# Input-quantisation maximum derived from the residual stream's row extremes, with FFN weight transposes and the second layer norm rescheduled across PE, ACT and DVE

A Trainium2 kernel in raw Bass, reviewed for correctness before it was run.

## The reference

~~~python
import numpy as np
import jax
import jax.numpy as jnp
def _softmax(x, axis=-1):
    return jax.nn.softmax(x, axis=axis)
def _gelu(x):
    return jax.nn.gelu(x, approximate=True)
def _silu(x):
    return jax.nn.silu(x)
def _sigmoid(x):
    return jax.nn.sigmoid(x)
def _layernorm(x, axis=-1, eps=1e-05):
    m = jnp.mean(x, axis=axis, keepdims=True)
    v = jnp.var(x, axis=axis, keepdims=True)
    return (x - m) / jnp.sqrt(v + eps)
def _scatter_add(tgt, idx, src, axis=0):
    return tgt.at[idx].add(src)
def _segment_sum(src, seg, n):
    return jax.ops.segment_sum(src, seg, n)
kernel_name = 'mk_vit_tower_d1_tok_img1024_r4_b172aa'
def setup_inputs(seed: int=0):
    np.random.seed(seed)
    _w = jnp.asarray
    def _rec_inputs():
        import jax
        import jax.numpy as jnp
        _rk = jax.random.key(seed)
        x = -0.000392918 + 0.999932 * jax.random.normal(jax.random.fold_in(_rk, 1), (8, 256, 256, 1), jnp.float32)
        return x
    x = _rec_inputs()
    def _L0_tok_setup():
        import jax, jax.numpy as jnp
        import numpy as np
        INV_SQRT2 = 0.7071067811865476
        LEVEL = 3
        def _split(x, axis):
            ax = axis % x.ndim
            sl0 = [slice(None)] * x.ndim
            sl0[ax] = slice(0, None, 2)
            sl1 = [slice(None)] * x.ndim
            sl1[ax] = slice(1, None, 2)
            x0, x1 = (x[tuple(sl0)], x[tuple(sl1)])
            return ((x0 + x1) * INV_SQRT2, (x0 - x1) * INV_SQRT2)
        def _merge(lo, hi, axis):
            ax = axis % lo.ndim
            e = (lo + hi) * INV_SQRT2
            o = (lo - hi) * INV_SQRT2
            s = jnp.stack([e, o], axis=ax + 1)
            shape = list(lo.shape)
            shape[ax] *= 2
            return s.reshape(shape)
        def _dwt2(x):
            lo, hi = _split(x, -1)
            a, h = _split(lo, -2)
            v, d = _split(hi, -2)
            return (a, h, v, d)
        def _idwt2(a, h, v, d):
            lo = _merge(a, h, -2)
            hi = _merge(v, d, -2)
            return _merge(lo, hi, -1)
        key = jax.random.key(seed)
        ks = jax.random.split(key, 8)
        B, H, W = (16, 256, 256)
        x = jax.random.normal(ks[0], (B, H, W, 1), dtype=jnp.float32)
        na = H // 8 * (W // 8)
        n2 = H // 4 * (W // 4)
        n1 = H // 2 * (W // 2)
        scale = 0.02
        Wa = jax.random.normal(ks[1], (na, 1), dtype=jnp.float32) * scale
        ba = jnp.zeros((1,), jnp.float32)
        Wd1 = jax.random.normal(ks[2], (3 * na, 3), dtype=jnp.float32) * scale
        bd1 = jnp.zeros((3,), jnp.float32)
        Wd2 = jax.random.normal(ks[3], (3 * n2, 3), dtype=jnp.float32) * scale
        bd2 = jnp.zeros((3,), jnp.float32)
        Wd3 = jax.random.normal(ks[4], (3 * n1, 3), dtype=jnp.float32) * scale
        bd3 = jnp.zeros((3,), jnp.float32)
        return {'x': x, 'Wa': Wa, 'ba': ba, 'Wd1': Wd1, 'bd1': bd1, 'Wd2': Wd2, 'bd2': bd2, 'Wd3': Wd3, 'bd3': bd3}
    _L0_tok_all = _L0_tok_setup()
    _L0_tok_in = {k: v for k, v in _L0_tok_all.items() if k in ('Wa', 'ba', 'Wd1', 'bd1', 'Wd2', 'bd2', 'Wd3', 'bd3')}
    del _L0_tok_all
    def _L0_attn_setup():
        import jax, jax.numpy as jnp
        import numpy as np
        D_MODEL = 256
        D_HIDDEN = 64
        key = jax.random.key(seed)
        ks = jax.random.split(key, 10)
        B, T = (4, 1024)
        s = lambda fan_in: 1.0 / np.sqrt(fan_in)
        return {'x': jax.random.normal(ks[0], (B, T, D_MODEL), dtype=jnp.float32), 'A': jnp.log(jnp.arange(1, D_HIDDEN + 1, dtype=jnp.float32)), 'Wb': jax.random.uniform(ks[1], (D_MODEL, D_HIDDEN), jnp.float32, -s(D_MODEL), s(D_MODEL)), 'bb': jax.random.uniform(ks[2], (D_HIDDEN,), jnp.float32, -s(D_MODEL), s(D_MODEL)), 'Wc': jax.random.uniform(ks[3], (D_HIDDEN, D_MODEL), jnp.float32, -s(D_HIDDEN), s(D_HIDDEN)), 'bc': jax.random.uniform(ks[4], (D_MODEL,), jnp.float32, -s(D_HIDDEN), s(D_HIDDEN)), 'Wd': jax.random.uniform(ks[5], (D_MODEL, D_MODEL), jnp.float32, -s(D_MODEL), s(D_MODEL)), 'bd': jax.random.uniform(ks[6], (D_MODEL,), jnp.float32, -s(D_MODEL), s(D_MODEL)), 'Wdelta': jax.random.uniform(ks[7], (D_MODEL, D_HIDDEN), jnp.float32, -s(D_MODEL), s(D_MODEL)), 'bdelta': jax.random.uniform(ks[8], (D_HIDDEN,), jnp.float32, -s(D_MODEL), s(D_MODEL))}
    _L0_attn_all = _L0_attn_setup()
    _L0_attn_in = {k: v for k, v in _L0_attn_all.items() if k in ('A', 'Wb', 'bb', 'Wc', 'bc', 'Wd', 'bd', 'Wdelta', 'bdelta')}
    del _L0_attn_all
    def _L0_ffn_setup():
        import jax, jax.numpy as jnp
        import numpy as np
        QMAX = 127.0
        def _ste_round(v):
            return v + jax.lax.stop_gradient(jnp.round(v) - v)
        def _act_fake_quant(x, clip_factor):
            scale = jax.nn.sigmoid(clip_factor) * jnp.max(jnp.abs(x)) / QMAX
            return jnp.clip(_ste_round(x / scale), -QMAX - 1.0, QMAX) * scale
        def _weight_fake_quant(w):
            scale = jnp.max(jnp.abs(w), axis=1, keepdims=True) / QMAX
            return jnp.clip(_ste_round(w / scale), -QMAX - 1.0, QMAX) * scale
        key = jax.random.key(seed)
        k1, k2, k3, k4 = jax.random.split(key, 4)
        B, S, H, I = (8, 2048, 256, 704)
        return {'x': jax.random.normal(k1, (B, S, H), dtype=jnp.float32), 'clip_x': jnp.full((1,), 4.0, dtype=jnp.float32), 'clip_down': jnp.full((1,), 4.0, dtype=jnp.float32), 'w_gate': jax.random.normal(k2, (I, H), dtype=jnp.float32) * 0.02, 'w_up': jax.random.normal(k3, (I, H), dtype=jnp.float32) * 0.02, 'w_down': jax.random.normal(k4, (H, I), dtype=jnp.float32) * 0.02}
    _L0_ffn_all = _L0_ffn_setup()
    _L0_ffn_in = {k: v for k, v in _L0_ffn_all.items() if k in ('clip_x', 'clip_down', 'w_gate', 'w_up', 'w_down')}
    del _L0_ffn_all
    return {'x': x, 'L0_tok_Wa': _L0_tok_in['Wa'], 'L0_tok_ba': _L0_tok_in['ba'], 'L0_tok_Wd1': _L0_tok_in['Wd1'], 'L0_tok_bd1': _L0_tok_in['bd1'], 'L0_tok_Wd2': _L0_tok_in['Wd2'], 'L0_tok_bd2': _L0_tok_in['bd2'], 'L0_tok_Wd3': _L0_tok_in['Wd3'], 'L0_tok_bd3': _L0_tok_in['bd3'], 'L0_attn_A': _L0_attn_in['A'], 'L0_attn_Wb': _L0_attn_in['Wb'], 'L0_attn_bb': _L0_attn_in['bb'], 'L0_attn_Wc': _L0_attn_in['Wc'], 'L0_attn_bc': _L0_attn_in['bc'], 'L0_attn_Wd': _L0_attn_in['Wd'], 'L0_attn_bd': _L0_attn_in['bd'], 'L0_attn_Wdelta': _L0_attn_in['Wdelta'], 'L0_attn_bdelta': _L0_attn_in['bdelta'], 'L0_ffn_clip_x': _L0_ffn_in['clip_x'], 'L0_ffn_clip_down': _L0_ffn_in['clip_down'], 'L0_ffn_w_gate': _L0_ffn_in['w_gate'], 'L0_ffn_w_up': _L0_ffn_in['w_up'], 'L0_ffn_w_down': _L0_ffn_in['w_down']}
def reference(x, L0_tok_Wa, L0_tok_ba, L0_tok_Wd1, L0_tok_bd1, L0_tok_Wd2, L0_tok_bd2, L0_tok_Wd3, L0_tok_bd3, L0_attn_A, L0_attn_Wb, L0_attn_bb, L0_attn_Wc, L0_attn_bc, L0_attn_Wd, L0_attn_bd, L0_attn_Wdelta, L0_attn_bdelta, L0_ffn_clip_x, L0_ffn_clip_down, L0_ffn_w_gate, L0_ffn_w_up, L0_ffn_w_down):
    import jax
    import jax.numpy as jnp
    def _L0_tok_ref(x, Wa, ba, Wd1, bd1, Wd2, bd2, Wd3, bd3):
        import jax, jax.numpy as jnp
        import numpy as np
        INV_SQRT2 = 0.7071067811865476
        LEVEL = 3
        def _split(x, axis):
            ax = axis % x.ndim
            sl0 = [slice(None)] * x.ndim
            sl0[ax] = slice(0, None, 2)
            sl1 = [slice(None)] * x.ndim
            sl1[ax] = slice(1, None, 2)
            x0, x1 = (x[tuple(sl0)], x[tuple(sl1)])
            return ((x0 + x1) * INV_SQRT2, (x0 - x1) * INV_SQRT2)
        def _merge(lo, hi, axis):
            ax = axis % lo.ndim
            e = (lo + hi) * INV_SQRT2
            o = (lo - hi) * INV_SQRT2
            s = jnp.stack([e, o], axis=ax + 1)
            shape = list(lo.shape)
            shape[ax] *= 2
            return s.reshape(shape)
        def _dwt2(x):
            lo, hi = _split(x, -1)
            a, h = _split(lo, -2)
            v, d = _split(hi, -2)
            return (a, h, v, d)
        def _idwt2(a, h, v, d):
            lo = _merge(a, h, -2)
            hi = _merge(v, d, -2)
            return _merge(lo, hi, -1)
        img = x[..., 0]
        B = img.shape[0]
        details = []
        cur = img
        for _ in range(LEVEL):
            cur, h, v, d = _dwt2(cur)
            details.append((h, v, d))
        aw = jax.nn.sigmoid(cur.reshape(B, -1) @ Wa + ba)
        rec = cur * aw[:, :, None]
        det_params = [(Wd1, bd1), (Wd2, bd2), (Wd3, bd3)]
        for (h, v, d), (Wd, bd) in zip(reversed(details), det_params):
            flat = jnp.stack([h, v, d], axis=1).reshape(B, -1)
            w = jax.nn.softmax(flat @ Wd + bd, axis=-1)
            rec = _idwt2(rec, h * w[:, 0, None, None], v * w[:, 1, None, None], d * w[:, 2, None, None])
        return rec
    def _L0_attn_ref(x, A, Wb, bb, Wc, bc, Wd, bd, Wdelta, bdelta):
        import jax, jax.numpy as jnp
        import numpy as np
        D_MODEL = 256
        D_HIDDEN = 64
        delta = jax.nn.softplus(jnp.einsum('btc,ch->bth', x, Wdelta) + bdelta)
        A_log = -jax.nn.softplus(A)
        A_bar_log = delta * A_log
        B_bar = delta * (jnp.einsum('btc,ch->bth', x, Wb) + bb)
        A_log_cum = jnp.clip(jnp.cumsum(A_bar_log, axis=1), -20.0, 20.0)
        A_log_cum_shifted = jnp.concatenate([jnp.zeros_like(A_log_cum[:, :1, :]), A_log_cum[:, :-1, :]], axis=1)
        B_shift = B_bar * jnp.exp(-A_log_cum_shifted)
        h = jnp.exp(A_log_cum) * jnp.cumsum(B_shift, axis=1)
        out = jnp.einsum('bth,hc->btc', h, Wc) + bc + jnp.einsum('btc,cd->btd', x, Wd) + bd
        return out
    def _L0_ffn_ref(x, clip_x, clip_down, w_gate, w_up, w_down):
        import jax, jax.numpy as jnp
        import numpy as np
        QMAX = 127.0
        def _ste_round(v):
            return v + jax.lax.stop_gradient(jnp.round(v) - v)
        def _act_fake_quant(x, clip_factor):
            scale = jax.nn.sigmoid(clip_factor) * jnp.max(jnp.abs(x)) / QMAX
            return jnp.clip(_ste_round(x / scale), -QMAX - 1.0, QMAX) * scale
        def _weight_fake_quant(w):
            scale = jnp.max(jnp.abs(w), axis=1, keepdims=True) / QMAX
            return jnp.clip(_ste_round(w / scale), -QMAX - 1.0, QMAX) * scale
        xq = _act_fake_quant(x, clip_x[0])
        gate = jnp.einsum('bsh,ih->bsi', xq, _weight_fake_quant(w_gate))
        up = jnp.einsum('bsh,ih->bsi', xq, _weight_fake_quant(w_up))
        h = _act_fake_quant(jax.nn.silu(gate) * up, clip_down[0])
        return jnp.einsum('bsi,hi->bsh', h, _weight_fake_quant(w_down))
    h = _L0_tok_ref(x, L0_tok_Wa, L0_tok_ba, L0_tok_Wd1, L0_tok_bd1, L0_tok_Wd2, L0_tok_bd2, L0_tok_Wd3, L0_tok_bd3)
    h = h + _L0_attn_ref(_layernorm(h, axis=-1), L0_attn_A, L0_attn_Wb, L0_attn_bb, L0_attn_Wc, L0_attn_bc, L0_attn_Wd, L0_attn_bd, L0_attn_Wdelta, L0_attn_bdelta)
    h = h + _L0_ffn_ref(_layernorm(h, axis=-1), L0_ffn_clip_x, L0_ffn_clip_down, L0_ffn_w_gate, L0_ffn_w_up, L0_ffn_w_down)
    return h
_drawn_inputs = setup_inputs
def setup_inputs(seed=0):
    import zlib
    import numpy as np
    out = dict(_drawn_inputs(seed))
    spreads = {'L0_tok_bd1': (0.0, 0.8), 'L0_tok_bd2': (0.0, 0.8), 'L0_tok_bd3': (0.0, 0.8)}
    factors = {'L0_attn_bc': 3.079,
     'L0_attn_bd': 5.923,
     'L0_ffn_w_gate': 8.0,
     'L0_ffn_w_up': 7.888,
     'L0_ffn_w_down': 8.0}
    for name, (base, spread) in spreads.items():
        noise = np.random.default_rng([zlib.crc32(name.encode()), seed]).standard_normal(out[name].shape)
        drawn = base * np.exp(spread * noise) if base else spread * noise
        out[name] = jnp.asarray(drawn.astype(out[name].dtype))
    for name, factor in factors.items():
        out[name] = (out[name] * factor).astype(out[name].dtype)
    return out
~~~

## The kernel before

This version passed the check below.

Parts that the change does not touch are left out, as marked.

~~~python
from contextlib import ExitStack
import concourse.bass as bass
from concourse import mybir
def build_tower(nc, x, dot_weights, mixer_weights, channel_params, row_params, gate_rows, up_rows, down_rows, out):
    fp32, bf16, i16 = mybir.dt.float32, mybir.dt.bfloat16, mybir.dt.int16
    ALU, ACT, AX = mybir.AluOpType, mybir.ActivationFunctionType, mybir.AxisListType
    P = 128
    IMAGES, T, C, _ = x.shape
    HALVES = 2
    B = IMAGES // HALVES
    S = P // B
    R = T // S
    CH = C // P
    HID = P // 2
    INTER = down_rows.shape[2] - HID
    NT = INTER // P
    REST = INTER - NT * P
    TILES = NT + 1
    BLK = 512
    NBLK = HALVES * P * R // BLK
    TPB = BLK // P
    PAIR = B // 2 * T
    QMAX = 127.0
    EPS = 1e-5
    NW = 10
    A_, V_, H_, D_ = range(4)
    REF_ORDER = (H_, V_, D_)
    with ExitStack() as ctx:
        def sb(name, shape, dt=fp32):
            return ctx.enter_context(nc.sbuf_tensor(name, shape, dt))
        def sem(name):
            return ctx.enter_context(nc.semaphore(name))
# ... lines 33 to 63 left out
        FIRST_LOADS = tuple(slice(r, r + R // 4) for r in range(0, R, R // 4))
# ... lines 65 to 121 left out
        winv = sb("winv", [P, 3, TILES])
        wg_i = raw.take([P, TILES, C], i16, 2)
        wu_i = raw.take([P, TILES, C], i16, 2)
        wdn_i = raw.take([P, CH, TILES * P], i16, 2)
        wg_q = wg_f[:, 0:TILES // 2, :].rearrange("p t c -> p (t c)").bitcast(bf16).rearrange("p (t c) -> p t c", t=TILES)
        wu_q = wu_f[:, 0:TILES // 2, :].rearrange("p t c -> p (t c)").bitcast(bf16).rearrange("p (t c) -> p t c", t=TILES)
        wdn_q = wdn_f[:, 0:CH // 2, :].rearrange("p a i -> p (a i)").bitcast(bf16).rearrange("p (a i) -> p a i", a=CH)
        wqT = sb("wqT", [P, 36, P], bf16)
        diag = sb("diag", [P, CH, P])
        dn_row = sb("dn_row", [P, C])
        out_row = sb("out_row", [P, C])
        sig = sb("sig", [P, 3, 2])
        xmax = sb("xmax", [P, 4])
        xtop = sb("xtop", [P, 1])
        gmax1 = sb("gmax1", [P, 1])
        xscale = sb("xscale", [P, 1])
        xinv = sb("xinv", [P, 1])
        gscale = sb("gscale", [P, 2, TILES])
        state_mem.clear()
        xq_i = state_mem.take([P, HALVES, R, C], i16, 2)
        xq = state_mem.take([P, HALVES, R, C], bf16, 2)
        xqT = state_mem.take([P, NBLK, CH, BLK], bf16, 2)
        NU = NBLK * NT + NBLK // 2
        SIL, UPS = 5, 2
        silu = state_mem.take([P, SIL, BLK])
        early.clear()
        act = early.take([P, NU, BLK])
        amax = sb("amax", [P, NU // 2])
        atop = sb("atop", [P, 1])
        amax1 = sb("amax1", [P, 1])
        ascale = sb("ascale", [P, 1])
        ainv = sb("ainv", [P, 1])
        raw.clear()
        act_i = raw.take([P, NU, BLK], i16, 2)
        up_s = raw.take([P, UPS, BLK])
        middle.clear()
        act_q = middle.take([P, NU, BLK], bf16, 2)
        WARM_NORM, WARM_PROJECT, WARM_FFN, WARM_DOWN, WARM_SCALE = 10, 4, 14, 16, 3
        NPAIR = HALVES * R // 2
        state_mem.clear()
        scaled = state_mem.take([P, 4, 2 * C])
        early.clear()
        res = early.take([P, NPAIR, 2 * C])
        bank = [ctx.enter_context(nc.psum_tensor(f"bank{n}", [P, 512], fp32)) for n in range(8)]
        OWN = [4, 0]
        def own(half, k):
            return bank[OWN[half] + k]
        def xq_bank(k, c):
            n = 6 + c if k == 0 else 6 + (k + 1) % 2
            at = 0 if k == 0 else c * BLK
# ... lines 172 to 187 left out
        var_ready, rstd_ready, nmr_ready = sem("var_ready"), sem("rstd_ready"), sem("nmr_ready")
        xn_ready, xn_late_ready, xnT_psum, xnT_ready = sem("xn_ready"), sem("xn_late_ready"), sem("xnT_psum"), sem("xnT_ready")
        proj_done, relu_ready, sp_ready = sem("proj_done"), sem("relu_ready"), sem("sp_ready")
        delta_ready, rate_ready, bbar_ready = sem("delta_ready"), sem("rate_ready"), sem("bbar_ready")
        alog_ready, edn_ready, eup_ready, hT_ready = sem("alog_ready"), sem("edn_ready"), sem("eup_ready"), sem("hT_ready")
        mix_done, mix_added = sem("mix_done"), sem("mix_added")
        bias_in, biased = sem("bias_in"), sem("biased")
        acol_parts, acol_ready = sem("acol_parts"), sem("acol_ready")
        winv_ready, wi_ready, wq_ready = sem("winv_ready"), sem("wi_ready"), sem("wq_ready")
        wqT_psum, wqT_ready = sem("wqT_psum"), sem("wqT_ready")
        diag_ready, dn_psum = sem("diag_ready"), sem("dn_psum")
        clip_e = sem("clip_e")
        xmax_ready, xinv_ready = sem("xmax_ready"), sem("xinv_ready")
        xtop_ready, xtops_psum = sem("xtop_ready"), sem("xtops_psum")
        atop_ready, atops_psum = sem("atop_ready"), sem("atops_psum")
        xqi_ready, gscale_ready = sem("xqi_ready"), sem("gscale_ready")
        xq_ready, xqT_psum, xqT_ready = sem("xq_ready"), sem("xqT_psum"), sem("xqT_ready")
        gate_done, up_done, silu_ready, act_ready = sem("gate_done"), sem("up_done"), sem("silu_ready"), sem("act_ready")
        amax_ready, ainv_ready = sem("amax_ready"), sem("ainv_ready")
        xqT_dve_ready, up_out, pool_act_ready = sem("xqT_dve_ready"), sem("up_out"), sem("pool_act_ready")
        acti_ready, actq_ready = sem("acti_ready"), sem("actq_ready")
        down_done, scaled_ready, res_ready = sem("down_done"), sem("scaled_ready"), sem("res_ready")
        dve_res_ready, stored = sem("dve_res_ready"), sem("stored")
        class Steps:
            def __init__(self, engine, semaphore):
                self.engine, self.semaphore, self.n = engine, semaphore, 0
            def mark(self, instruction):
                self.n += 1
                instruction.then_inc(self.semaphore, 1)
                return self.n
            def wait(self, n):
                self.engine.wait_ge(self.semaphore, n)
            def link(self, instruction):
                self.wait(self.mark(instruction))
        units = []
        for k in range(NBLK):
# ... lines 224 to 228 left out
            unit_of[t, k0] = u
            if k1 is not None:
                unit_of[t, k1] = u
        UNITS_BY_BLOCK = [sum(1 for _, k0, k1 in units if max(k0, k1 or 0) <= k) for k in range(NBLK)]
        QUANT_ORDER, BLOCK_DONE = [], {}
        for k in range(NBLK):
            if k % 2 == 0:
                QUANT_ORDER.append(unit_of[NT, k])
            QUANT_ORDER += [unit_of[t, k] for t in range(NT)]
            BLOCK_DONE[k] = len(QUANT_ORDER)
        ROUND_ON_DVE = QUANT_ORDER[0:6:2] + QUANT_ORDER[7::3]
        GROUPS = ((0, 1), (1, 0))
        LAST_ACT_ROWS = 5
        ACT_ROWS = (R, R // 2)
        POOL_PAIRS = (0, 1, 2, 3)
        BLOCKS_BY_UNIT = 2
        POOL_UNITS = range(1, NU - 2, 2)
        def pool_units(n):
            return sum(1 for u in range(n) if u in POOL_UNITS)
        def dve_units(n):
            return n - pool_units(n)
        block = ctx.enter_context(nc.Block())
        @block.sync
        def _(sp_eng):
            xv = x.rearrange("(h b) (s r) c o -> h (b s) r (c o)", h=HALVES, s=S)
# ... lines 254 to 277 left out
        def _(pool):
# ... lines 279 to 289 left out
            for level, (lo, hi) in enumerate(((0, 3), (3, 6), (6, NW))):
                for b in range(B):
                    step = seq.mark(nc.gpsimd.affine_select(
                        out=strip_mask[:, lo:hi, :], in_=strip_mask[:, lo:hi, :], compare_op=ALU.not_equal,
                        fill=0.5 ** (level + 1), base=-S * b, pattern=[[0, hi - lo], [-1, S]], channel_multiplier=1))
                    seq.wait(step)
            for k, scale in enumerate((0.25, 0.0625, 0.015625, 0.015625)):
                seq.mark(nc.gpsimd.memset(level_scale[:, k:k + 1], scale))
# ... lines 298 to 304 left out
            def add_bias(half):
                pool.wait_ge(xn_ready, half * ACT_ROWS[0] + ACT_ROWS[half])
                if half:
                    pool.wait_ge(xn_late_ready, HALVES * R - sum(ACT_ROWS))
                for n in range(R // 2):
                    rows = h[:, half, 2 * n:2 * n + 2, :]
# ... lines 311 to 323 left out
            for m, u in enumerate(POOL_UNITS):
                pool.wait_ge(silu_ready, u + 1)
                pool.wait_ge(up_out, m + 1)
                nc.gpsimd.tensor_tensor(act[:, u, :], up_s[:, m % UPS, :], silu[:, u % SIL, :],
                                        ALU.mult).then_inc(pool_act_ready, 1)
            for n in POOL_PAIRS:
                half, g = divmod(n, R // 2)
# ... lines 331 to 335 left out
        def _(pe):
# ... lines 337 to 343 left out
            def haar_level(n):
# ... lines 345 to 363 left out
                last.then_inc(haar_psum, 1)
            def bands_transposed(half, first, end):
                pieces = [band[0][:, half, b, r * P:(r + 1) * P] for b in REF_ORDER for r in range(4)]
                pieces += [band[1][:, half, b, :] for b in REF_ORDER]
# ... lines 368 to 386 left out
            def coarse_dots(half):
# ... lines 388 to 390 left out
                    nc.tensor.matmul(lg[:, 3 * S:6 * S], bandT[:, half, 12 + b, :],
                                     wT2[:, b, :, :], start=(b == 0), stop=(b == 2))
                nc.tensor.matmul(lg[:, 6 * S:10 * S], bandT[:, half, 15, :], wT3[:, :, :],
                                 start=True, stop=True).then_inc(dots_done, 1)
            def logits(half):
                if half == 0:
                    pe.wait_ge(rows_sem, 16)
                    pe.wait_ge(consts, 1)
                pe.wait_ge(part_ready, half + 1)
                lz = own(half, 0)[:, NW * S:NW * S + NW]
                nc.tensor.matmul(lz, same_image[:, :], part[:, half, :], start=True, stop=False)
                nc.tensor.matmul(lz, ones[0:1, :], bias10[:, :], start=False, stop=True).then_inc(logits_done, 1)
            def ffn_weights_transposed():
                for n in range(36):
                    kind, t, c = n // 12, n // 2 % 6, n % 2
                    if n % 12 == 0:
                        pe.wait_ge(wq_ready, kind + 1)
                    if n == 0:
                        pe.wait_ge(mix_added, R // 2)
                    if n == 32:
                        pe.wait_ge(wqT_ready, 1)
                    if kind < 2:
                        src = (wg_q, wu_q)[kind][:, t, c * P:(c + 1) * P]
                    else:
                        src = wdn_q[:, c, t * P:(t + 1) * P]
                    dst = own(0, n // 8 % 4)[:, :].bitcast(bf16)[:, (n % 8) * P:(n % 8 + 1) * P]
                    last = transpose(dst, src, ident16[:, :])
                    if n % 8 == 7 or n == 35:
                        last.then_inc(wqT_psum, 1)
                pe.wait_ge(diag_ready, 1)
                pe.wait_ge(wqT_ready, 2)
                for c in range(CH):
                    last = nc.tensor.matmul(own(0, 1)[:, c * P:(c + 1) * P], ones[:, :], diag[:, c, :],
                                            start=True, stop=True)
                last.then_inc(dn_psum, 1)
            def xn_transposed(half, g):
                for c in range(CH):
                    for i in range(4):
                        r = 4 * g + i
                        if r >= ACT_ROWS[half]:
                            pe.wait_ge(xn_late_ready, half * (R - ACT_ROWS[0]) + r - ACT_ROWS[half] + 1)
                        else:
                            pe.wait_ge(xn_ready, half * ACT_ROWS[0] + r + 1)
                        last = transpose(own(half, 2 * g + c)[:, i * P:(i + 1) * P],
                                         xn[:, half, r, c * P:(c + 1) * P], ident[:, :])
# ... lines 436 to 447 left out
            MIX = [2, 3, 0, 1]
            def mix_direct(half, banks):
                for n in banks:
                    if n == 2:
# ... lines 452 to 454 left out
                    for i in range(2):
                        for c in range(CH):
                            nc.tensor.matmul(own(half, MIX[n])[:, i * C:(i + 1) * C], xnT[:, half, c, (2 * n + i) * P:(2 * n + i + 1) * P],
                                             wd_t[:, c, :], start=(i == 0 and c == 0), stop=False,
                                             skip_group_check=True)
            def mix_state(half, banks):
                pe.wait_ge(hT_ready, half + 1)
                for n in banks:
                    for i in range(2):
                        dst = own(half, MIX[n])[:, i * C:(i + 1) * C]
                        for pair in range(2):
                            p = slice(pair * HID, (pair + 1) * HID)
                            last = nc.tensor.matmul(dst[p, :], hT[p, half, 2 * n + i::R], wc_t[p, :], start=False,
                                                    stop=True, skip_group_check=True)
                    last.then_inc(mix_done, 1)
            def xq_transposed(k):
                pe.wait_ge(xq_ready, k + 1)
                if k == 0:
                    pe.wait_ge(wqT_ready, 6)
                if k == 1:
                    pe.wait_ge(xqT_ready, 1)
                if k > 1:
                    pe.wait_ge(xqT_dve_ready, k - 1)
                for c in range(CH):
                    dst = xq_bank(k, c)
                    for i in range(TPB):
                        half, r = divmod(k * TPB + i, R)
                        last = transpose(dst[:, i * P:(i + 1) * P],
                                         xq[:, half, r, c * P:(c + 1) * P], ident16[:, :])
                    if c == CH - 1 or k == 0:
                        last.then_inc(xqT_psum, 1)
            def gate_up(u):
                t, k0, k1 = units[u]
                k = max(k0, k1 or 0)
                if k < 2:
                    pe.wait_ge(xqT_dve_ready, k + 1)
                if k != 1:
                    pe.wait_ge(xqT_ready, max(k, 1))
                for kind, done in ((0, gate_done), (1, up_done)):
                    if u >= 3:
                        if kind == 0:
                            pe.wait_ge(silu_ready, u - 2)
                        elif u - 3 in POOL_UNITS:
                            pe.wait_ge(up_out, pool_units(u - 2))
                        else:
                            pe.wait_ge(act_ready, dve_units(u - 2))
                    dst = bank[2 * (u % 3) + kind]
# ... lines 502 to 556 left out
            keep_warm(WARM_NORM, own(0, 3))
            for g in GROUPS[0]:
                xn_transposed(0, g)
            keep_warm(WARM_PROJECT, own(1, 3))
            projections(0)
            mix_direct(0, (0, 1))
            xn_transposed(1, GROUPS[1][0])
            mix_direct(0, (2,))
            xn_transposed(1, GROUPS[1][1])
            mix_direct(0, (3,))
            projections(1)
            mix_state(0, range(R // 2))
            mix_direct(1, range(R // 2))
            mix_state(1, range(R // 2))
            ffn_weights_transposed()
            pe.wait_ge(xmax_ready, 1)
            keep_warm(WARM_FFN, own(1, 3))
            pe.wait_ge(xtop_ready, 1)
            spread(own(1, 2)[:, 0:P], xtop[:, 0:1]).then_inc(xtops_psum, 1)
            keep_warm(WARM_SCALE, own(1, 3))
            xq_transposed(0)
            for k in range(NBLK):
                first = UNITS_BY_BLOCK[k - 1] if k else 0
                for u in range(first, UNITS_BY_BLOCK[k]):
                    if u == first + 2 and k + 1 < NBLK:
                        xq_transposed(k + 1)
                    gate_up(u)
            keep_warm(WARM_DOWN, bank[7])
# ... lines 585 to 592 left out
        def _(sc):
# ... lines 594 to 619 left out
            def quantise_weights(kind):
# ... lines 621 to 629 left out
                last.then_inc(wi_ready, 1)
            def ffn_weights_out(groups):
                for g in groups:
                    n = min(8, 36 - 8 * g)
                    sc.wait_ge(wqT_psum, g + 1)
                    nc.scalar.activation(wqT[:, 8 * g:8 * g + n, :].rearrange("p n q -> p (n q)"),
                                         own(0, g % 4)[:, :].bitcast(bf16)[:, 0:n * P], ACT.Copy).then_inc(wqT_ready, 1)
                if 4 in groups:
                    sc.wait_ge(dn_psum, 1)
                    nc.scalar.activation(dn_row[:, :], own(0, 1)[:, 0:C], ACT.Copy).then_inc(wqT_ready, 1)
            def normalise(norm, half, rows):
                sc.wait_ge(nmr_ready, norm * HALVES + half + 1)
                for r in rows:
                    nc.scalar.activation(xn[:, half, r, :], h[:, half, r, :], ACT.Identity,
                                         bias=nmr[:, norm, half, r:r + 1],
                                         scale=rstd[:, norm, half, r:r + 1]).then_inc(xn_ready, 1)
            def xn_out(half):
                for m, g in enumerate(GROUPS[half]):
# ... lines 648 to 652 left out
            def softplus(half):
                sc.wait_ge(proj_done, 2 * half + 1)
                step = seq.mark(nc.scalar.activation(za[:, half, :], own(half, 0)[:, :], ACT.Abs, bias=cols[:, 2:3]))
                nc.scalar.activation(relu[:, half, :], own(half, 0)[:, :], ACT.Relu, bias=cols[:, 2:3]).then_inc(relu_ready, 1)
                seq.wait(step)
                seq.link(nc.scalar.activation(za[:, half, :], za[:, half, :], ACT.Exp, scale=-1.0))
                nc.scalar.activation(sp[:, half, :], za[:, half, :], ACT.Ln, bias=1.0).then_inc(sp_ready, 1)
# ... lines 660 to 688 left out
            xn_out(0)
            softplus(0)
            decay_rate(0)
            normalise(0, 1, range(ACT_ROWS[1]))
            decays(0)
            xn_out(1)
            softplus(1)
            decay_rate(1)
            quantise_weights(0)
            decays(1)
            quantise_weights(1)
            quantise_weights(2)
            normalise(1, 0, range(R))
            ffn_weights_out(range(3))
            normalise(1, 1, range(LAST_ACT_ROWS))
            ffn_weights_out(range(3, 5))
            nc.scalar.preload_act_table_set("silu_and_others")
            def xq_out(k):
                sc.wait_ge(xqT_psum, k + 2)
                nc.scalar.activation(xqT[:, k, :, :].rearrange("p c t -> p (c t)"),
                                     bank[6 + (k + 1) % 2][:, :].bitcast(bf16), ACT.Copy).then_inc(xqT_ready, 1)
            sc.wait_ge(xinv_ready, 1)
            nc.scalar.activation(xq_i[:, 0, TPB:R, :], xn[:, 0, TPB:R, :], ACT.Copy, scale=xinv[:, :]).then_inc(xqi_ready, 1)
            sc.wait_ge(xqT_psum, 1)
            nc.scalar.activation(xqT[:, 0, 0, :], xq_bank(0, 0), ACT.Copy).then_inc(xqT_ready, 1)
            sc.wait_ge(gscale_ready, 1)
            for u, (t, k0, k1) in enumerate(units):
                if u - 2 in UNITS_BY_BLOCK[0:2]:
                    xq_out(2 + UNITS_BY_BLOCK.index(u - 2))
# ... lines 718 to 737 left out
        def _(dve):
            seq = Steps(dve, dve_seq)
            tt, ts, stt = nc.vector.tensor_tensor, nc.vector.tensor_scalar, nc.vector.scalar_tensor_tensor
            def analyse_level(n, half):
# ... lines 742 to 744 left out
                def across(src, rr):
                    tt(lh[:, 0, rr, :], src[:, rr, 0::2], src[:, rr, 1::2], ALU.add)
                    return seq.mark(tt(lh[:, 1, rr, :], src[:, rr, 0::2], src[:, rr, 1::2], ALU.subtract))
                def down(first, end):
                    for op, lo in ((ALU.subtract, H_), (ALU.add, A_)):
                        for k in range(2):
# ... lines 751 to 753 left out
                if n == 0:
                    for loaded, rr in zip(x_in[:-1], FIRST_LOADS):
                        dve.wait_ge(loaded, 16)
                        step = across(xt[:, half, :, :], rr)
                        if rr.stop in (R // 2, R):
                            seq.wait(step)
                            last = down(rr.stop - R // 2, rr.stop)
                else:
                    src = band[n - 1][:, half, A_, :].rearrange("p (r c) -> p r c", r=rows)
                    seq.wait(across(src, slice(0, rows)))
                    last = down(0, rows)
                last.then_inc(bands[half], 1)
# ... lines 766 to 775 left out
            def own_strips(half):
# ... lines 777 to 780 left out
                seq.link(tt(picked[:, half, :, :].rearrange("p j s -> p (j s)"), own(half, 0)[:, 0:NW * S],
                            strip_mask[:, :, :].rearrange("p j s -> p (j s)"), ALU.mult))
                nc.vector.tensor_reduce(part[:, half, :], picked[:, half, :, :], AX.X, ALU.add).then_inc(part_ready, 1)
            def shifted_logits(half):
                dve.wait_ge(logits_done, half + 1)
# ... lines 786 to 789 left out
                tt(zc[:, half, 0:9].rearrange("p (l j) -> p l j", j=3), l9,
                   top[:, half, :].unsqueeze(2).to_broadcast([P, 3, 3]), ALU.subtract).then_inc(z_ready, 1)
            def band_weights(half):
                dve.wait_ge(ez_ready, half + 1)
# ... lines 794 to 798 left out
                tt(wts[:, half, :].rearrange("p (l j) -> p l j", j=3), e9,
                   rscl[:, half, 0:3].unsqueeze(2).to_broadcast([P, 3, 3]), ALU.mult).then_inc(wts_ready, 1)
                dve.wait_ge(wts_ready, half + 1)
                seq.mark(ts(avg3[:, half, :], band[2][:, half, A_, :], rscl[:, half, 3:4], None, ALU.mult))
                seq.link(ts(wneg[:, half, :], wts[:, half, :], -1.0, None, ALU.mult))
            def synthesise_level(n, half):
# ... lines 805 to 812 left out
                for odd, w in enumerate((wts, wneg)):
                    step = seq.mark(stt(dst[:, 1, odd::2, :], bandv[:, D_, :, :], w[:, half, 3 * n + 2:3 * n + 3], vert,
                                        ALU.mult, ALU.add))
                seq.wait(step)
                full = rec[n] if n else h[:, half, :, :]
                tt(full[:, :, 0::2], dst[:, 0, :, :], dst[:, 1, :, :], ALU.add)
                seq.link(tt(full[:, :, 1::2], dst[:, 0, :, :], dst[:, 1, :, :], ALU.subtract))
            def moments(norm, half, n):
                return seq.mark(nc.vector.bn_stats(stats[:, norm, half, 2 * n:2 * n + 2, :].rearrange("p r k -> p (r k)"),
                                                   h[:, half, 2 * n:2 * n + 2, :].rearrange("p r c -> p c r")))
            def variances(norm, half, step):
                seq.wait(step)
                ts(var[:, norm, half, :], stats[:, norm, half, :, 2], 1.0 / C, EPS, ALU.mult, ALU.add).then_inc(var_ready, 1)
            def centre(norm, half):
                dve.wait_ge(rstd_ready, norm * HALVES + half + 1)
                stt(nmr[:, norm, half, :], stats[:, norm, half, :, 1], -1.0, rstd[:, norm, half, :],
                    ALU.mult, ALU.mult).then_inc(nmr_ready, 1)
            def normalise_rows(norm, half, rows):
                dve.wait_ge(nmr_ready, norm * HALVES + half + 1)
                for r in rows:
                    ts(xn[:, half, r, :], h[:, half, r, :], rstd[:, norm, half, r:r + 1], nmr[:, norm, half, r:r + 1], ALU.mult,
                       ALU.add).then_inc(xn_late_ready, 1)
            def small_coefficients():
                dve.wait_ge(acol_parts, 1)
                seq.link(tt(acol[:, 4:5], acol[:, 2:3], acol[:, 3:4], ALU.add))
                ts(acol[:, 4:5], acol[:, 4:5], -1.0, None, ALU.mult).then_inc(acol_ready, 1)
                dve.wait_ge(clip_e, 1)
                seq.link(ts(sig[:, 1, :], sig[:, 0, :], 1.0, None, ALU.add))
                seq.link(nc.vector.reciprocal(sig[:, 2, :], sig[:, 1, :]))
                seq.link(ts(sig[:, 2, :], sig[:, 2, :], 1.0 / QMAX, None, ALU.mult))
            def weight_maxima(kind):
# ... lines 844 to 850 left out
                return seq.mark(nc.vector.tensor_reduce(dst, src, AX.X, ALU.max, apply_absolute_value=True))
            def weight_scales(step):
                seq.wait(step)
                for kind, n in ((0, TILES), (1, TILES), (2, CH)):
                    step = seq.mark(ts(wscale[:, kind, 0:n], wabs[:, kind, 0:n], 1.0 / QMAX, None, ALU.mult))
                seq.wait(step)
                for kind, n in ((0, TILES), (1, TILES), (2, CH)):
                    last = nc.vector.reciprocal(winv[:, kind, 0:n], wscale[:, kind, 0:n])
# ... lines 859 to 862 left out
            def clamp_weights(kind):
                dve.wait_ge(wi_ready, kind + 1)
                src, dst = ((wg_i, wg_q), (wu_i, wu_q), (wdn_i, wdn_q))[kind]
                ts(dst[:, :, :], src[:, :, :], QMAX, -QMAX - 1.0, ALU.min, ALU.max).then_inc(wq_ready, 1)
            def scan_order(v):
                return v.rearrange("p (r q) -> p q r", r=R)
# ... lines 869 to 873 left out
            def state_input(half):
# ... lines 875 to 877 left out
                stt(images(bbar[:, half, :]), scan_order(own(half, 1)[:, :]), cols[:, 1:2], images(delta[:, :]),
                    ALU.add, ALU.mult).then_inc(bbar_ready, 1)
            def log_decay(half):
                dve.wait_ge(rate_ready, half + 1)
                seq.link(nc.vector.tensor_tensor_scan(csum[:, :], restart[:, :], rate[:, :], 0.0,
                                                      ALU.mult, ALU.add))
                ts(alog[:, half, :], csum[:, :], -20.0, 20.0, ALU.max, ALU.min).then_inc(alog_ready, 1)
            def state(half):
                dve.wait_ge(edn_ready, half + 1)
# ... lines 887 to 889 left out
                                                      ALU.mult, ALU.add))
                dve.wait_ge(eup_ready, half + 1)
                tt(hT[:, half, :], eup[:, half, :], hs[:, :], ALU.mult).then_inc(hT_ready, 1)
            def add_mix(half, pairs):
                for n in pairs:
                    dve.wait_ge(mix_done, half * R // 2 + n + 1)
                    dve.wait_ge(biased, half * R // 2 + n + 1)
                    rows = h[:, half, 2 * n:2 * n + 2, :].rearrange("p r c -> p (r c)")
                    tt(rows, own(half, (2, 3, 0, 1)[n])[:, :], rows, ALU.add).then_inc(mix_added, 1)
                    dve.wait_ge(mix_added, half * R // 2 + n + 1)
                    step = moments(1, half, n)
                return step
            def maximum(half, k, rows):
                return nc.vector.tensor_reduce(xmax[:, k:k + 1], xn[:, half, rows, :].rearrange("p r c -> p (r c)"), AX.X,
                                               ALU.max, apply_absolute_value=True)
            for n in range(3):
                analyse_level(n, 0)
            second = across_second()
            own_strips(0)
            seq.wait(second)
            down_second(ALU.subtract, H_)
            shifted_logits(0)
            down_second(ALU.add, A_).then_inc(bands[1], 1)
            band_weights(0)
            synthesise_level(2, 0)
            synthesise_level(1, 0)
            synthesise_level(0, 0)
# ... lines 917 to 940 left out
            weight_scales(weight_maxima(2))
            step_size(1)
            state_input(1)
            log_decay(1)
            add_mix(0, (0,))
            state(1)
            clamp_weights(0)
            add_mix(0, (1,))
            step = add_mix(0, (2, 3))
            variances(1, 0, step)
            clamp_weights(1)
            clamp_weights(2)
            add_mix(1, (0,))
            centre(1, 0)
            step = add_mix(1, (1, 2, 3))
            variances(1, 1, step)
            dve.wait_ge(xn_ready, sum(ACT_ROWS) + R)
            maximum(0, 0, slice(0, R)).then_inc(xmax_ready, 1)
            centre(1, 1)
            normalise_rows(1, 1, range(LAST_ACT_ROWS, R))
            dve.wait_ge(xn_late_ready, HALVES * R - sum(ACT_ROWS) + R - LAST_ACT_ROWS)
            maximum(1, 1, slice(LAST_ACT_ROWS, R)).then_inc(xmax_ready, 1)
            for k, rows in ((2, slice(0, 3)), (3, slice(3, LAST_ACT_ROWS))):
                dve.wait_ge(xn_ready, sum(ACT_ROWS) + R + rows.stop)
                maximum(1, k, rows).then_inc(xmax_ready, 1)
            dve.wait_ge(xmax_ready, 4)
            nc.vector.tensor_reduce(xtop[:, :], xmax[:, :], AX.X, ALU.max).then_inc(xtop_ready, 1)
            dve.wait_ge(xtops_psum, 1)
            seq.link(nc.vector.tensor_reduce(gmax1[:, :], own(1, 2)[:, 0:P], AX.X, ALU.max))
            seq.link(tt(xscale[:, :], gmax1[:, :], sig[:, 2, 0:1], ALU.mult))
            nc.vector.reciprocal(xinv[:, :], xscale[:, :]).then_inc(xinv_ready, 1)
            dve.wait_ge(xinv_ready, 1)
            def quantise_input(k):
                half, g = divmod(k, R // TPB)
                rows = slice(g * TPB, (g + 1) * TPB)
                if k == 1:
                    dve.wait_ge(xqi_ready, 1)
                else:
                    seq.link(ts(xq_i[:, half, rows, :], xn[:, half, rows, :], xinv[:, 0:1], None, ALU.mult))
                ts(xq[:, half, rows, :], xq_i[:, half, rows, :], QMAX, -QMAX - 1.0, ALU.min, ALU.max).then_inc(xq_ready, 1)
            quantise_input(0)
            ts(gscale[:, :, :], wscale[:, 0:2, :], xscale[:, 0:1], None, ALU.mult).then_inc(gscale_ready, 1)
            dve.wait_ge(xqT_psum, 2)
            nc.vector.tensor_copy(xqT[:, 0, 1, :], xq_bank(0, 1)).then_inc(xqT_dve_ready, 1)
            quantise_input(1)
            dve.wait_ge(gscale_ready, 1)
            quantise_input(2)
            def pair_maximum(m):
# ... lines 989 to 991 left out
                nc.vector.tensor_reduce(amax[:, m:m + 1], act[:, 2 * m:2 * m + 2, :].rearrange("p a t -> p (a t)"),
                                        AX.X, ALU.max, apply_absolute_value=True).then_inc(amax_ready, 1)
            for u, (t, k0, k1) in enumerate(units):
                if u not in POOL_UNITS:
                    dve.wait_ge(silu_ready, u + 1)
                    dve.wait_ge(up_done, u + 1)
                    stt(act[:, u, :], bank[2 * (u % 3) + 1][:, :], gscale[:, 1, t:t + 1], silu[:, u % SIL, :],
                        ALU.mult, ALU.mult).then_inc(act_ready, 1)
                if u == 0:
                    quantise_input(3)
# ... lines 1002 to 1007 left out
            dve.wait_ge(amax_ready, NU // 2)
            nc.vector.tensor_reduce(atop[:, :], amax[:, :], AX.X, ALU.max).then_inc(atop_ready, 1)
            dve.wait_ge(atops_psum, 1)
            seq.link(nc.vector.tensor_reduce(amax1[:, :], bank[6][:, 0:P], AX.X, ALU.max))
            seq.link(tt(ascale[:, :], amax1[:, :], sig[:, 2, 1:2], ALU.mult))
            nc.vector.reciprocal(ainv[:, :], ascale[:, :]).then_inc(ainv_ready, 1)
            dve.wait_ge(ainv_ready, 1)
            def clamp(u):
                ts(act_q[:, u, :], act_i[:, u, :], QMAX, -QMAX - 1.0, ALU.min, ALU.max).then_inc(actq_ready, 1)
            def residual(n, first, tiles):
                half, g = divmod(n, R // 2)
                cut = slice(first * C, (first + tiles) * C)
# ... lines 1020 to 1023 left out
                if n in POOL_PAIRS:
                    step.then_inc(scaled_ready, 1)
                else:
                    seq.link(step)
                    step = tt(res[:, n, cut], scaled[:, n % 4, cut], rows, ALU.add)
                    step.then_inc(dve_res_ready, 1)
            def slot_free(n):
                if n >= 4 and n - 4 in POOL_PAIRS:
# ... lines 1032 to 1037 left out
            for m, u in enumerate(QUANT_ORDER + [None]):
                if u in ROUND_ON_DVE:
                    rounded[u] = seq.mark(ts(act_i[:, u, :], act[:, u, :], ainv[:, 0:1], None, ALU.mult))
                if m:
                    v = QUANT_ORDER[m - 1]
                    if v in rounded:
                        seq.wait(rounded[v])
                    else:
                        on_act += 1
# ... lines 1047 to 1060 left out
def laid_out(i):
    import numpy as np
    P, C, HID = 128, 256, 64
# ... lines 1064 to 1073 left out
    mixer_weights = np.concatenate([by_channel(i["L0_attn_Wdelta"]), by_channel(i["L0_attn_Wb"]),
                                    by_channel(i["L0_attn_Wd"]), np.tile(np.asarray(i["L0_attn_Wc"]), (2, 1))], 1)
    per_channel = [np.tile(np.asarray(i[n]), P // len(i[n]))
# ... lines 1077 to 1083 left out
    return {"x": np.asarray(i["x"]), "dot_weights": dot_weights, "mixer_weights": mixer_weights,
            "channel_params": np.stack(per_channel, 1), "row_params": np.tile(np.concatenate(rows), (3, 1)),
            "gate_rows": by_tile(i["L0_ffn_w_gate"]), "up_rows": by_tile(i["L0_ffn_w_up"]), "down_rows": down}
def kernel(**inputs):
# ... lines 1088 to 1092 left out
    for name, a in laid_out(inputs).items():
        a = np.ascontiguousarray(a)
        arrays[f"in_{name}"] = a
        args.append(nc.dram_tensor(f"in_{name}", a.shape, mybir.dt.from_np(a.dtype), kind="ExternalInput").ap())
    shape = inputs["x"].shape[:3]
    args.append(nc.dram_tensor("out", shape, mybir.dt.float32, kind="ExternalOutput").ap())
# ... lines 1099 to 1101 left out
~~~

## The change

The scale of the FFN input quantiser needs max|layernorm(h)|. Instead of reducing the normalised rows, DVE now takes each row's maximum and minimum of `h`, subtracts the mean already held in `stats`, and multiplies the larger reach by `rstd`, so the scale no longer waits for normalisation. ACT takes over all rows of the second norm. Most FFN weight transposes move between the mixer matmuls of half 1, and the waits on their evacuation are relaxed to what each PSUM bank needs.

~~~diff
--- before.py
+++ after.py
@@ -130,9 +130,12 @@
         diag = sb("diag", [P, CH, P])
         dn_row = sb("dn_row", [P, C])
         out_row = sb("out_row", [P, C])
         sig = sb("sig", [P, 3, 2])
-        xmax = sb("xmax", [P, 4])
+        hmax = sb("hmax", [P, HALVES, R])
+        hmin = sb("hmin", [P, HALVES, R])
+        reach = sb("reach", [P, HALVES, R])
+        xmax = sb("xmax", [P, HALVES, R])
         xtop = sb("xtop", [P, 1])
         gmax1 = sb("gmax1", [P, 1])
         xscale = sb("xscale", [P, 1])
         xinv = sb("xinv", [P, 1])
@@ -155,9 +158,9 @@
         act_i = raw.take([P, NU, BLK], i16, 2)
         up_s = raw.take([P, UPS, BLK])
         middle.clear()
         act_q = middle.take([P, NU, BLK], bf16, 2)
-        WARM_NORM, WARM_PROJECT, WARM_FFN, WARM_DOWN, WARM_SCALE = 10, 4, 14, 16, 3
+        WARM_NORM, WARM_PROJECT, WARM_FFN, WARM_DOWN, WARM_SCALE = 10, 4, 10, 16, 3
         NPAIR = HALVES * R // 2
         state_mem.clear()
         scaled = state_mem.take([P, 4, 2 * C])
         early.clear()
@@ -196,9 +199,9 @@
         winv_ready, wi_ready, wq_ready = sem("winv_ready"), sem("wi_ready"), sem("wq_ready")
         wqT_psum, wqT_ready = sem("wqT_psum"), sem("wqT_ready")
         diag_ready, dn_psum = sem("diag_ready"), sem("dn_psum")
         clip_e = sem("clip_e")
-        xmax_ready, xinv_ready = sem("xmax_ready"), sem("xinv_ready")
+        xinv_ready = sem("xinv_ready")
         xtop_ready, xtops_psum = sem("xtop_ready"), sem("xtops_psum")
         atop_ready, atops_psum = sem("atop_ready"), sem("atops_psum")
         xqi_ready, gscale_ready = sem("xqi_ready"), sem("gscale_ready")
         xq_ready, xqT_psum, xqT_ready = sem("xq_ready"), sem("xqT_psum"), sem("xqT_ready")
@@ -237,9 +240,8 @@
             QUANT_ORDER += [unit_of[t, k] for t in range(NT)]
             BLOCK_DONE[k] = len(QUANT_ORDER)
         ROUND_ON_DVE = QUANT_ORDER[0:6:2] + QUANT_ORDER[7::3]
         GROUPS = ((0, 1), (1, 0))
-        LAST_ACT_ROWS = 5
         ACT_ROWS = (R, R // 2)
         POOL_PAIRS = (0, 1, 2, 3)
         BLOCKS_BY_UNIT = 2
         POOL_UNITS = range(1, NU - 2, 2)
@@ -399,10 +401,10 @@
                 pe.wait_ge(part_ready, half + 1)
                 lz = own(half, 0)[:, NW * S:NW * S + NW]
                 nc.tensor.matmul(lz, same_image[:, :], part[:, half, :], start=True, stop=False)
                 nc.tensor.matmul(lz, ones[0:1, :], bias10[:, :], start=False, stop=True).then_inc(logits_done, 1)
-            def ffn_weights_transposed():
-                for n in range(36):
+            def ffn_weights_transposed(first, end):
+                for n in range(first, end):
                     kind, t, c = n // 12, n // 2 % 6, n % 2
                     if n % 12 == 0:
                         pe.wait_ge(wq_ready, kind + 1)
                     if n == 0:
@@ -416,8 +418,9 @@
                     dst = own(0, n // 8 % 4)[:, :].bitcast(bf16)[:, (n % 8) * P:(n % 8 + 1) * P]
                     last = transpose(dst, src, ident16[:, :])
                     if n % 8 == 7 or n == 35:
                         last.then_inc(wqT_psum, 1)
+            def down_scales_spread():
                 pe.wait_ge(diag_ready, 1)
                 pe.wait_ge(wqT_ready, 2)
                 for c in range(CH):
                     last = nc.tensor.matmul(own(0, 1)[:, c * P:(c + 1) * P], ones[:, :], diag[:, c, :],
@@ -469,9 +472,9 @@
                     last.then_inc(mix_done, 1)
             def xq_transposed(k):
                 pe.wait_ge(xq_ready, k + 1)
                 if k == 0:
-                    pe.wait_ge(wqT_ready, 6)
+                    pe.wait_ge(wqT_ready, 4)
                 if k == 1:
                     pe.wait_ge(xqT_ready, 1)
                 if k > 1:
                     pe.wait_ge(xqT_dve_ready, k - 1)
@@ -485,8 +488,10 @@
                         last.then_inc(xqT_psum, 1)
             def gate_up(u):
                 t, k0, k1 = units[u]
                 k = max(k0, k1 or 0)
+                if u == 2:
+                    pe.wait_ge(wqT_ready, 6)
                 if k < 2:
                     pe.wait_ge(xqT_dve_ready, k + 1)
                 if k != 1:
                     pe.wait_ge(xqT_ready, max(k, 1))
@@ -565,12 +570,17 @@
             xn_transposed(1, GROUPS[1][1])
             mix_direct(0, (3,))
             projections(1)
             mix_state(0, range(R // 2))
-            mix_direct(1, range(R // 2))
-            mix_state(1, range(R // 2))
-            ffn_weights_transposed()
-            pe.wait_ge(xmax_ready, 1)
+            mix_direct(1, (0, 1))
+            ffn_weights_transposed(0, 32)
+            mix_state(1, (0, 1))
+            for n in (2, 3):
+                mix_direct(1, (n,))
+                mix_state(1, (n,))
+            ffn_weights_transposed(32, 36)
+            down_scales_spread()
+            pe.wait_ge(mix_added, R)
             keep_warm(WARM_FFN, own(1, 3))
             pe.wait_ge(xtop_ready, 1)
             spread(own(1, 2)[:, 0:P], xtop[:, 0:1]).then_inc(xtops_psum, 1)
             keep_warm(WARM_SCALE, own(1, 3))
@@ -697,13 +707,13 @@
             quantise_weights(0)
             decays(1)
             quantise_weights(1)
             quantise_weights(2)
+            nc.scalar.preload_act_table_set("silu_and_others")
+            ffn_weights_out(range(4))
             normalise(1, 0, range(R))
-            ffn_weights_out(range(3))
-            normalise(1, 1, range(LAST_ACT_ROWS))
-            ffn_weights_out(range(3, 5))
-            nc.scalar.preload_act_table_set("silu_and_others")
+            ffn_weights_out(range(4, 5))
+            normalise(1, 1, range(R))
             def xq_out(k):
                 sc.wait_ge(xqT_psum, k + 2)
                 nc.scalar.activation(xqT[:, k, :, :].rearrange("p c t -> p (c t)"),
                                      bank[6 + (k + 1) % 2][:, :].bitcast(bf16), ACT.Copy).then_inc(xqT_ready, 1)
@@ -898,11 +908,18 @@
                     tt(rows, own(half, (2, 3, 0, 1)[n])[:, :], rows, ALU.add).then_inc(mix_added, 1)
                     dve.wait_ge(mix_added, half * R // 2 + n + 1)
                     step = moments(1, half, n)
                 return step
-            def maximum(half, k, rows):
-                return nc.vector.tensor_reduce(xmax[:, k:k + 1], xn[:, half, rows, :].rearrange("p r c -> p (r c)"), AX.X,
-                                               ALU.max, apply_absolute_value=True)
+            def extremes(half, n):
+                rows = slice(2 * n, 2 * n + 2)
+                nc.vector.tensor_reduce(hmax[:, half, rows], h[:, half, rows, :], AX.X, ALU.max)
+                return seq.mark(nc.vector.tensor_reduce(hmin[:, half, rows], h[:, half, rows, :], AX.X, ALU.min))
+            def reach_from_mean(half, step):
+                seq.wait(step)
+                mean = stats[:, 1, half, :, 1]
+                tt(hmax[:, half, :], hmax[:, half, :], mean, ALU.subtract)
+                seq.link(tt(hmin[:, half, :], mean, hmin[:, half, :], ALU.subtract))
+                return seq.mark(tt(reach[:, half, :], hmax[:, half, :], hmin[:, half, :], ALU.max))
             for n in range(3):
                 analyse_level(n, 0)
             second = across_second()
             own_strips(0)
@@ -949,31 +966,31 @@
             step = add_mix(0, (2, 3))
             variances(1, 0, step)
             clamp_weights(1)
             clamp_weights(2)
-            add_mix(1, (0,))
+            for n in range(R // 2):
+                step = extremes(0, n)
+            reach_from_mean(0, step)
             centre(1, 0)
-            step = add_mix(1, (1, 2, 3))
-            variances(1, 1, step)
-            dve.wait_ge(xn_ready, sum(ACT_ROWS) + R)
-            maximum(0, 0, slice(0, R)).then_inc(xmax_ready, 1)
+            for n in range(R // 2 - 1):
+                add_mix(1, (n,))
+                extremes(1, n)
+            variances(1, 1, add_mix(1, (R // 2 - 1,)))
+            step = reach_from_mean(1, extremes(1, R // 2 - 1))
+            seq.wait(step)
             centre(1, 1)
-            normalise_rows(1, 1, range(LAST_ACT_ROWS, R))
-            dve.wait_ge(xn_late_ready, HALVES * R - sum(ACT_ROWS) + R - LAST_ACT_ROWS)
-            maximum(1, 1, slice(LAST_ACT_ROWS, R)).then_inc(xmax_ready, 1)
-            for k, rows in ((2, slice(0, 3)), (3, slice(3, LAST_ACT_ROWS))):
-                dve.wait_ge(xn_ready, sum(ACT_ROWS) + R + rows.stop)
-                maximum(1, k, rows).then_inc(xmax_ready, 1)
-            dve.wait_ge(xmax_ready, 4)
-            nc.vector.tensor_reduce(xtop[:, :], xmax[:, :], AX.X, ALU.max).then_inc(xtop_ready, 1)
+            seq.link(tt(xmax[:, :, :], reach[:, :, :], rstd[:, 1, :, :], ALU.mult))
+            nc.vector.tensor_reduce(xtop[:, :], xmax[:, :, :].rearrange("p a r -> p (a r)"), AX.X,
+                                    ALU.max).then_inc(xtop_ready, 1)
             dve.wait_ge(xtops_psum, 1)
             seq.link(nc.vector.tensor_reduce(gmax1[:, :], own(1, 2)[:, 0:P], AX.X, ALU.max))
             seq.link(tt(xscale[:, :], gmax1[:, :], sig[:, 2, 0:1], ALU.mult))
             nc.vector.reciprocal(xinv[:, :], xscale[:, :]).then_inc(xinv_ready, 1)
             dve.wait_ge(xinv_ready, 1)
             def quantise_input(k):
                 half, g = divmod(k, R // TPB)
                 rows = slice(g * TPB, (g + 1) * TPB)
+                dve.wait_ge(xn_ready, sum(ACT_ROWS) + half * R + rows.stop)
                 if k == 1:
                     dve.wait_ge(xqi_ready, 1)
                 else:
                     seq.link(ts(xq_i[:, half, rows, :], xn[:, half, rows, :], xinv[:, 0:1], None, ALU.mult))
~~~

## The check

The check is the build for the chip, then a run in the instruction-level simulator with its race detector on. The run must end, and the outputs must be finite and agree with the reference within bounds. The ways it can end:

A. it passes
B. a data race: two accesses to the same memory (SBUF, PSUM or DRAM) that nothing orders, a PSUM bank conflict among them
C. a semaphore race: a wait that different increments can meet, or an increment or clear that is not ordered with a wait and can change what the wait sees
D. deadlock or hang: instructions wait on each other for ever, whether the build finds the cycle, the simulator stops, or the run times out
E. NaN or inf turns up in an output or on the way
F. wrong values: finite, but they differ from the reference by more than the check allows
G. a read of memory that was never written or still holds another tile's data, or an access out of bounds
H. the build refuses the kernel: no space, an operand or instruction that the hardware rules do not allow, or a check of the builder such as low-precision accumulation
I. the chip stops the program with an error

## The review, before the run

Constants: R=8, HALVES=2, ACT_ROWS=(8,4), TPB=4, 36 weight transposes. `own(0,·)` is banks 4-7 and `own(1,·)` is banks 0-3.

**DVE arithmetic: safe.**
- `extremes` reads `h` only after `add_mix` has waited on its own `mix_added`.
- `reach_from_mean` waits on the last marked reduce, which also covers the unmarked `hmax` reduce before it. The `hmin` link covers the in-place `hmax`.
- `stats[..., 1]` is the row mean that `centre` already uses. `variances` waits for its last write.
- `seq.wait(step)` covers `reach`, and `centre(1, 1)` waits for `rstd_ready` 4 before `rstd[:, 1, :, :]` is read.
- The result differs from max|xn| only by rounding.

**PE order and banks: safe.**
- Transposes 0-31 fill banks 4-7 after `mix_added` 4. They need `wq_ready` 1-3, and DVE's clamps do not depend on `mix_state(1, ...)`, so no cycle forms.
- The open groups of `mix_direct(1, (0, 1))` sit in banks 2 and 3, which the transposes do not touch.
- `mix_done` still rises in n order to 8.
- Transpose 32 reuses bank 4 after `wqT_ready` 1. The spread of down scales reuses bank 5 after 2.
- `xq_transposed(0)` reuses banks 6 and 7 after 4. Gate and up weights are n<24, which is groups 0-2, so 4 is enough for them too.
- `gate_up(2)` writes banks 4 and 5 after `wqT_ready` 6, and total increments are 5+1=6.
- `pe.wait_ge(mix_added, R)` protects banks 2 and 3 from the warm-up matmuls and `spread`.

**Counts: safe.** `xn_ready` reaches 12+8+8=28. `quantise_input` waits for 16, 20, 24 and 28. `xn_late_ready` now stops at 4, and the visible waits ask for no more.

**ACT progress: safe.** `ffn_weights_out(range(4))` needs only transposes 0-31. Group 4 and `dn_psum` follow from PE without needing `normalise(1, 1, ...)`. Copy and Identity are filler functions in every table set.

**Least trusted: `xn` on ACT.** ACT writes `xn[:, 0, r, :]` in `normalise(1, 0, range(R))`. It later reads the same bytes in
`nc.scalar.activation(xq_i[:, 0, TPB:R, :], xn[:, 0, TPB:R, :], ACT.Copy, scale=xinv[:, :])`.
The only wait directly before that read is `sc.wait_ge(xinv_ready, 1)`.

In the old version this wait was sufficient. DVE executed `dve.wait_ge(xn_ready, sum(ACT_ROWS) + R)`, that is 20, before `maximum(0, ...)`, and `xinv` followed from that maximum. The change removes that link: `xinv` now follows from `h`, `stats` and `rstd`. The new `xn_ready` waits are inside `quantise_input`, after `xinv_ready`, and order only DVE's reads.

Other paths back to ACT:
- `nmr_ready` 4 comes from `centre(1, 1)`, which waits for no `xn_ready` from norm 1.
- `wqT_psum` 5 and `dn_psum` need at most `wqT_ready` 2, which ACT signalled before `normalise(1, 0, ...)`.
- `xtops_psum` follows `mix_added` and `xtop_ready`, and neither follows from the new `xn`.

No semaphore observes increments 17-20 of `xn_ready` before ACT reads rows 4-7. Ten activations lie between write and read, so real data would probably be right. Queue order alone is still not completion: the Trainium skill ("VectorE: DVE Perf Modes") reports stale same-engine reads without a semaphore, although it also says one intervening DVE op hid them. This kernel waits for its own ACT results elsewhere: `softplus` calls `seq.wait(step)` before reading `za`, even with the Relu activation in between. A happens-before detector should report this read-after-write. The missing line is `sc.wait_ge(xn_ready, sum(ACT_ROWS) + R)`.

**Space:** about 240 more bytes per partition, which is unlikely to matter.

Chances: A 0.28, B 0.63, C 0.01, D 0.03, E 0.005, F 0.02, G 0.01, H 0.01, I 0.005.

Forecast: B

## The result

The version failed with a data race.

~~~text
RaceCondition: Single-core race (core 0)
READ(early) without proper synchronization with prior op WRITE(early) which is Activation instruction #83, but this READ is only synchronized with Activation instructions through #76.
Prior Instruction I-1035 : ACT Activation out=[dt.float32@early_set+1024:[[14208, 128], [1, 256]]] in=[dt.float32@h0_set+1024:[[4096, 128], [1, 256]], dt.float32@nmr_set+20:[[32, 128], [1, 1]], dt.float32@rstd_set+20:[[32, 128], [1, 1]], 0] func=ActivationFunctionType.Identity  update:S[xn_ready]++1
Current Instruction I-1053 : ACT Activation wait:S[xinv_ready]>=1 out=[dt.int16@state_mem_set+1024:[[22528, 128], [1, 1024]]] in=[dt.float32@early_set+1024:[[14208, 128], [1, 1024]], 0, dt.float32@xinv_set:[[1, 128], [1, 1]], 0] func=ActivationFunctionType.Copy  update:S[xqi_ready]++1
~~~

## The repair

A later version passed the same check. Against the failing version:

~~~diff
--- before.py
+++ after.py
@@ -712,18 +712,19 @@
             ffn_weights_out(range(4))
             normalise(1, 0, range(R))
             ffn_weights_out(range(4, 5))
             normalise(1, 1, range(R))
             def xq_out(k):
                 sc.wait_ge(xqT_psum, k + 2)
                 nc.scalar.activation(xqT[:, k, :, :].rearrange("p c t -> p (c t)"),
                                      bank[6 + (k + 1) % 2][:, :].bitcast(bf16), ACT.Copy).then_inc(xqT_ready, 1)
             sc.wait_ge(xinv_ready, 1)
+            sc.wait_ge(xn_ready, sum(ACT_ROWS) + R)
             nc.scalar.activation(xq_i[:, 0, TPB:R, :], xn[:, 0, TPB:R, :], ACT.Copy, scale=xinv[:, :]).then_inc(xqi_ready, 1)
             sc.wait_ge(xqT_psum, 1)
             nc.scalar.activation(xqT[:, 0, 0, :], xq_bank(0, 0), ACT.Copy).then_inc(xqT_ready, 1)
             sc.wait_ge(gscale_ready, 1)
             for u, (t, k0, k1) in enumerate(units):
                 if u - 2 in UNITS_BY_BLOCK[0:2]:
                     xq_out(2 + UNITS_BY_BLOCK.index(u - 2))
                 sc.wait_ge(gate_done, u + 1)
                 if u >= SIL:
~~~

## Why

**The fault.** ACT writes `xn` in `normalise(1, 0, range(R))` and later reads it back in `nc.scalar.activation(xq_i[:, 0, TPB:R, :], xn[:, 0, TPB:R, :], ACT.Copy, scale=xinv[:, :])`. The only wait directly before that read is `sc.wait_ge(xinv_ready, 1)`. After the change, nothing behind `xinv_ready` depends on the second norm's rows.

**Which accesses the tool names.**
- With R = 8 and C = 256, the read of `early_set+1024` over 1024 elements is rows 4 to 7 of half 0.
- The write at the same offset, 256 elements long, is row 4.
- Its operands agree: `h0_set+1024` is row 4. `rstd_set+20` and `nmr_set+20` are norm 1, half 0, row 4, since 16 + 4 = 20.
- So the write is the r = 4 trip of `normalise(1, 0, range(R))`, the first row inside the slice `TPB:R`.

**Why it was ordered before.** The old DVE code ran `dve.wait_ge(xn_ready, sum(ACT_ROWS) + R)`, which is 8 + 4 + 8 = 20, before `maximum(0, 0, slice(0, R))`. That maximum fed `xtop`, the spread on PE, `gmax1`, `xscale` and `xinv`. ACT's wait on `xinv_ready` therefore also told it that its own rows had landed.

**What removed the order.** `xtop` now comes from `h`, `stats` and `rstd` through `extremes`, `reach_from_mean` and the product into `xmax`. The `xn_ready` waits moved into `quantise_input`, which DVE reaches only after `xinv` is signalled. They order DVE's reads and carry nothing back to ACT before its Copy.

**Where #76 comes from.** If consecutive activations have consecutive numbers, row 4 as #83 puts row 0 at #79. The four activations of `ffn_weights_out(range(4))` are then #75 to #78, and #76 is group 1, the second increment of `wqT_ready`. PE waits for exactly that in `pe.wait_ge(wqT_ready, 2)` inside `down_scales_spread`, before it issues the spread that raises `xtops_psum`. From there the knowledge passes to DVE, to `xinv_ready` and to ACT. It stops seven activations short of the write. The numbering rule is an inference, but the match is close.

**The repair.** One line was added: `sc.wait_ge(xn_ready, sum(ACT_ROWS) + R)`.
- `xn_ready` is incremented in `normalise`, on ACT, in program order. The first norm gives 12 and `normalise(1, 0, range(R))` gives 8, so 20 means rows 0 to 7 of half 0 are complete.
- The later eight increments, from half 1, cannot stand in for these, because they follow them on the same in-order engine.
- The increments come before the wait in ACT's own order, so the wait cannot block itself.

This is a real completion wait on the producer. It cures the race and does not merely hide it.

The printed repair changes nothing else, and the result passed the same check. The derived maximum, the split weight transposes and the relaxed `wqT_ready` waits therefore stand as written.

**Not settled.** The failing run stopped at the race, so its output values are not known. Rows 5, 6 and 7 have the same missing order by the code, but the tool names only row 4.

## On a chip

Nothing shown proves harm on a chip: ACT's queue is in order, and ten activations lie between the write of row 7, the last one read, and the Copy. The Trainium skill page "VectorE: DVE Perf Modes" reports stale same-engine reads between two consecutive Vector instructions without a semaphore, and says that one intervening Vector instruction removed them. If ACT behaves alike, which is not shown, the data would probably be right here, but ACT had no completion wait that guaranteed it.

## The review in hindsight

The forecast was right. The deciding step was to ask what `sc.wait_ge(xinv_ready, 1)` still implied after the change, and to find that the old chain through `dve.wait_ge(xn_ready, sum(ACT_ROWS) + R)` had gone. The list "Other paths back to ACT" then closed the alternatives. Its item on `wqT_ready` 2 agrees with the tool's "through #76", and the missing line it named is the repair, word for word.

One sentence is too broad: "No semaphore observes increments 17-20 of `xn_ready` before ACT reads rows 4-7." DVE's `quantise_input(1)` does wait for 20, and that wait is not ordered against ACT's read. The accurate statement is that no such observation is carried back to ACT before the read. The conclusion does not change.

## What to carry to other kernels

When a value is recomputed from earlier data to shorten a dependency chain, list every wait that relied on the old chain, including reads on the engine that produced the data. A semaphore such as `xinv_ready` can carry an order its name does not mention. Moving the producer wait to one consumer protects that consumer and what is ordered after it, not a reader on another path. Program order on one engine did not satisfy the race detector, even with thirteen activations between the reported write of row 4 and the read.
